# A change to a kernel

A Trainium2 kernel in raw Bass. Each change is traced through the code before it is run; then its result is given, and at the end why.

## The inputs

From the reference program:

~~~python
kernel_name = 'mk_lm_tower_d1_tok_ids256_r4_0626ef'
~~~

The reference program's inputs, by name, type and shape:

~~~text
x: int32 [8, 256]
L0_tok_emb: float32 [50257, 64]
L0_tok_W: float32 [64, 64, 9]
L0_tok_b: float32 [64]
L0_attn_W_ih_0: float32 [256, 64]
L0_attn_W_hh_0: float32 [256, 256]
L0_attn_b_ih_0: float32 [256]
L0_attn_b_hh_0: float32 [256]
L0_attn_W_ih_1: float32 [256, 256]
L0_attn_W_hh_1: float32 [256, 256]
L0_attn_b_ih_1: float32 [256]
L0_attn_b_hh_1: float32 [256]
L0_attn_fc_w: float32 [64, 256]
L0_attn_fc_b: float32 [64]
L0_ffn_router_w: float32 [8, 64]
L0_ffn_w1: float32 [8, 64, 64]
L0_ffn_b1: float32 [8, 64]
L0_ffn_w2: float32 [8, 64, 64]
L0_ffn_b2: float32 [8, 64]
~~~

## The kernel

This version passes the check below.

~~~python
import concourse.bass as bass
from concourse import mybir
from contextlib import ExitStack
F32 = mybir.dt.float32
BF16 = mybir.dt.bfloat16
I32 = mybir.dt.int32
U32 = mybir.dt.uint32
ALU = mybir.AluOpType
ACT = mybir.ActivationFunctionType
AX = mybir.AxisListType
BATCH, TIME = 8, 256
VOCAB, D, TAPS = 50257, 64, 9
HID = 256
EXPERTS = 8
HALO = TAPS // 2
PAD = 2 * HALO
STEPS = 16
TOK = STEPS * BATCH
TILES = TIME // STEPS
SUB = 8
LAG = SUB + 2
PARTS = 3
KT = HID // 128
WIN = TAPS * D
FT = (WIN + 127) // 128
PAIRS = EXPERTS // 2
EPS = 1e-5
def hi(ap):
    return ap.bitcast(BF16)[..., 1::2]
def build(nc, ids, table, conv_w, conv_b, wih0, whh0, bih0, bhh0, wih1, whh1, bih1, bhh1,
          fc_w, fc_b, router, w1, b1, w2, b2, ident, sel, expert_no, out):
    out_v = out.rearrange("b t d -> t b d")
    with ExitStack() as ctx:
        def sb(name, shape, dt=F32):
            return ctx.enter_context(nc.sbuf_tensor(name, shape, dt))
        def bank(name):
            return ctx.enter_context(nc.psum_tensor(name, [128, 512], F32))
        def sem(name):
            return ctx.enter_context(nc.semaphore(name))
        whh_sb = [sb(f"whh{l}", [128, PARTS, KT * HID]) for l in range(2)]
        wih1_sb = sb("wih1_sb", [128, KT * HID])
        wih0_sb = sb("wih0_sb", [D + 1, HID])
        bias1 = sb("bias1", [1, PARTS, HID])
        b_tmp = sb("b_tmp", [D + 1, HID])
        b1_tmp = sb("b1_tmp", [1, HID])
        conv_sb = sb("conv_sb", [128, FT, D])
        fc_sb = sb("fc_sb", [128, KT, D])
        conv_bias = sb("conv_bias", [D, 1])
        fc_bias = sb("fc_bias", [D, 1])
        router_sb = sb("router_sb", [D, EXPERTS])
        w1_sb = sb("w1_sb", [D + 1, EXPERTS * D])
        w2_sb = sb("w2_sb", [128, PAIRS, D])
        b2_sb = sb("b2_sb", [EXPERTS, D])
        id_sb = sb("id_sb", [128, 128])
        sel_f = sb("sel_f", [PARTS * EXPERTS, PAIRS * 128])
        sel_sb = sb("sel_sb", [PARTS * EXPERTS, PAIRS * 128], BF16)
        eno_sb = sb("eno_sb", [128, EXPERTS])
        ones = sb("ones", [1, SUB * BATCH], BF16)
        zeros = sb("zeros", [128, 128], BF16)
        half_neg = sb("half_neg", [128, 1])
        warm = sb("warm", [1, 1])
        ids_sb = sb("ids_sb", [TOK, TILES], I32)
        start_f = sb("start_f", [TOK, TILES])
        start_row = sb("start_row", [TOK, TILES], U32)
        row_now = sb("row_now", [TOK, 1], U32)
        window = sb("window", [TOK, WIN])
        winT = sb("winT", [128, FT, TOK])
        convT = sb("convT", [D, TOK])
        h_now = sb("h_now", [TOK, D])
        h_all = sb("h_all", [TOK, TILES * D])
        stats1, mv1, ve1, rs1 = sb("stats1", [TOK, 6]), sb("mv1", [TOK, 2]), sb("ve1", [TOK, 1]), sb("rs1", [TOK, 1])
        stats2, mv2, ve2, rs2 = sb("stats2", [TOK, 6]), sb("mv2", [TOK, 2]), sb("ve2", [TOK, 1]), sb("rs2", [TOK, 1])
        xn = sb("xn", [TOK, D + 1])
        xT = sb("xT", [D + 1, STEPS * BATCH])
        hid = [sb(f"hid{l}", [128, STEPS, KT, PARTS, BATCH]) for l in range(2)]
        z = [sb(f"z{l}", [128, KT, BATCH]) for l in range(2)]
        fcT = sb("fcT", [D, TOK])
        h2 = sb("h2", [TOK, D])
        xn2 = sb("xn2", [TOK, D + 1])
        x2T = sb("x2T", [D + 1, TOK])
        hx = sb("hx", [TOK, D])
        top = sb("top", [TOK, 8])
        top_i = sb("top_i", [TOK, 8], U32)
        top_f = sb("top_f", [TOK, 2])
        gap = sb("gap", [TOK, 2])
        rw = sb("rw", [TOK, 2])
        share = sb("share", [TOK, 2])
        c1 = sb("c1", [TOK, EXPERTS])
        c2 = sb("c2", [TOK, EXPERTS])
        comb = sb("comb", [TOK, PARTS, EXPERTS])
        combT = sb("combT", [PARTS * EXPERTS, TOK])
        act = sb("act", [128, PAIRS, TOK])
        actc = sb("actc", [128, PAIRS, TOK])
        yT = sb("yT", [D, TOK])
        o_sb = sb("o_sb", [TOK, D])
        pre = [[bank(f"pre{l}{j}") for j in range(2)] for l in range(2)]
        bank_t, bank_a, bank_f, bank_u = bank("bank_t"), bank("bank_a"), bank("bank_f"), bank("bank_u")
        pre_v = [[p[:, 0:KT * SUB * 24].rearrange("p (m s c) -> p m s c", m=KT, s=SUB) for p in pl] for pl in pre]
        winT_ps = bank_t[:, :].rearrange("p (f t) -> p f t", t=TOK)
        cb_ps = winT_ps
        win4_ps, convT_ps = bank_a[0:64, 0:128], bank_a[0:D, 128:256]
        h_ps, xT_ps = bank_a[:, 256:256 + D], bank_a[0:D + 1, 320:448]
        fcT_ps, h2_ps, x2T_ps = bank_f[0:D, 0:128], bank_f[:, 128:128 + D], bank_f[0:D + 1, 192:320]
        logit_ps, combT_ps = bank_f[:, 320:328], bank_f[0:24, 336:464]
        u_ps = bank_u[:, :].rearrange("p (e t) -> p e t", t=TOK)
        yT_ps, y_ps = bank_u[0:D, 0:128], bank_u[:, 128:128 + D]
        ld_ids, ld_rnn0, ld_rnn1, ld_conv, ld_moe, ld_misc, ld_bias = (
            sem(n) for n in ("ld_ids", "ld_rnn0", "ld_rnn1", "ld_conv", "ld_moe", "ld_misc", "ld_bias"))
        init_done, split0, split1, split_own, moe_ready, starts_ready = (
            sem(n) for n in ("init_done", "split0", "split1", "split_own", "moe_ready", "starts_ready"))
        prod_done = [sem("prod_done0"), sem("prod_done1")]
        sum_done = [sem("sum_done0"), sem("sum_done1")]
        tanh_done = [sem("tanh_done0"), sem("tanh_done1")]
        rest_done = [sem("rest_done0"), sem("rest_done1")]
        state_ready = [sem("state_ready0"), sem("state_ready1")]
        (gathered, win_t, win_sb, conv_done, conv_sb_done, h_t, h_sb, st1a, st1, var1, rs1_done, xn_done,
         xT_t, xT_sb) = (sem(n) for n in (
             "gathered", "win_t", "win_sb", "conv_done", "conv_sb_done", "h_t", "h_sb", "st1a", "st1", "var1",
             "rs1_done", "xn_done", "xT_t", "xT_sb"))
        (fc_done, fc_sb_done, h2_t, h2_done, st2a, st2, var2, rs2_done, xn2_done, x2T_t, x2T_sb, logit_done, hx_done,
         top_done, topi_done, gap_done, rw_done, c12, comb_hi, comb_rest, comb_done, combT_t, combT_sb,
         u_done, cb_done, index_done, act_done, actc_done, y_done, yT_sb, y_t, o_done, stored) = (sem(n) for n in (
             "fc_done", "fc_sb_done", "h2_t", "h2_done", "st2a", "st2", "var2", "rs2_done", "xn2_done", "x2T_t", "x2T_sb",
             "logit_done", "hx_done", "top_done", "topi_done", "gap_done", "rw_done", "c12", "comb_hi",
             "comb_rest", "comb_done", "combT_t", "combT_sb", "u_done", "cb_done", "index_done", "act_done", "actc_done",
             "y_done", "yT_sb", "y_t", "o_done", "stored"))
        h_saved, share_done = sem("h_saved"), sem("share_done")
        block = ctx.enter_context(nc.Block())
        FULL = dict(gather=True, l0=True, l1_old=True, l1_new=True, a=True, f1=True, f2=True)
        def only(**k):
            return {**dict.fromkeys(FULL, False), **k}
        FIRST = [(-1, only(a=True, gather=True)), (0, only(l0=True, l1_new=True, a=True, gather=True)),
                 (1, {**FULL, "f2": False}), (2, FULL)]
        LAST = [(TILES - 2, {**FULL, "gather": False}), (TILES - 1, {**FULL, "a": False, "gather": False}), (TILES, only(l1_old=True, f1=True, f2=True)),
                (TILES + 1, only(f2=True))]
        LOOP = (3, TILES - 2)
        def periods(eng, body):
            for i, has in FIRST:
                body(i, has)
            with eng.Fori(*LOOP) as i:
                body(i, FULL)
            for i, has in LAST:
                body(i, has)
        def reach(eng, semaphore, value):
            if isinstance(value, int) and value <= 0:
                return
            eng.wait_ge(semaphore, value)
        def waits_apart(eng, *waits):
            waits = [(semaphore, v if isinstance(v, int) else eng.to_reg(v)) for semaphore, v in waits]
            eng.wait_ge(init_done, 6)
            for semaphore, value in waits:
                reach(eng, semaphore, value)
        def l1_here(has, s):
            return has["l1_old"] if s < LAG else has["l1_new"]
        @block.sync
        def _(sp):
            sp.dma_start(ids_sb[:], ids).then_inc(ld_ids, 16)
            sp.dma_start(id_sb[:], ident).then_inc(ld_conv, 16)
            sp.dma_start(wih0_sb[0:D, :], wih0).then_inc(ld_bias, 16)
            sp.dma_start(wih0_sb[D:D + 1, :], bih0).then_inc(ld_bias, 16)
            sp.dma_start(b_tmp[D:D + 1, :], bhh0).then_inc(ld_bias, 16)
            sp.dma_start(whh_sb[0][:, 0, :].rearrange("p (k m) -> p k m", k=KT),
                         whh0.rearrange("(k p) m -> p k m", p=128)).then_inc(ld_rnn0, 16)
            sp.dma_start(wih1_sb[:].rearrange("p (k m) -> p k m", k=KT),
                         wih1.rearrange("(k p) m -> p k m", p=128)).then_inc(ld_rnn1, 16)
            sp.dma_start(whh_sb[1][:, 0, :].rearrange("p (k m) -> p k m", k=KT),
                         whh1.rearrange("(k p) m -> p k m", p=128)).then_inc(ld_rnn1, 16)
            sp.dma_start(bias1[0:1, 0, :], bih1).then_inc(ld_rnn1, 16)
            sp.dma_start(b1_tmp[:], bhh1).then_inc(ld_rnn1, 16)
            sp.dma_start(w1_sb[0:D, :], w1).then_inc(ld_moe, 16)
            sp.dma_start(w1_sb[D:D + 1, :], b1).then_inc(ld_moe, 16)
            sp.dma_start(w2_sb[:], w2.rearrange("(g p) d -> p g d", p=128)).then_inc(ld_moe, 16)
            sp.dma_start(b2_sb[:], b2).then_inc(ld_moe, 16)
            sp.dma_start(router_sb[:], router).then_inc(ld_moe, 16)
            sp.dma_start(sel_f[:], sel).then_inc(ld_moe, 16)
            sp.dma_start(eno_sb[:], expert_no).then_inc(ld_moe, 16)
            def store(t):
                sp.wait_ge(o_done, t + 1)
                sp.dma_start(out_v[bass.ds(t * STEPS, STEPS), :, :], o_sb[:]).then_inc(stored, 16)
            with sp.Fori(0, TILES) as t:
                store(t)
            sp.wait_ge(stored, 16 * TILES)
        @block.gpsimd
        def _(pool):
            nc.gpsimd.memset(half_neg[:], -0.5).then_inc(init_done, 1)
            nc.gpsimd.memset(xn[:, D:D + 1], 1.0).then_inc(init_done, 1)
            nc.gpsimd.memset(xn2[:, D:D + 1], 1.0).then_inc(init_done, 1)
            pool.wait_ge(init_done, 6)
            pool.wait_ge(starts_ready, 1)
            def gather(t):
                reach(pool, win_t, t)
                reach(pool, gathered, 16 * t)
                nc.gpsimd.tensor_copy(row_now[:], start_row[:, bass.ds(t, 1)])
                pool.drain()
                pool.indirect_dma_start(out=window[:, :], out_offset=None, in_=table,
                                        in_offset=bass.IndirectOffsetOnAxis(ap=row_now[:, 0:1], axis=0)
                                        ).then_inc(gathered, 16)
            gather(0)
            def body(i, has):
                if has["f2"]:
                    t = i - 2
                    pool.wait_ge(top_done, t + 1)
                    reach(pool, rw_done, t)
                    nc.gpsimd.tensor_tensor(gap[:, 0:1], top[:, 0:1], top[:, 1:2], ALU.subtract)
                    nc.gpsimd.tensor_tensor(gap[:, 1:2], top[:, 1:2], top[:, 0:1], ALU.subtract).then_inc(gap_done, 1)
                    waits_apart(pool, (topi_done, t + 1), (rw_done, t + 1))
                    nc.gpsimd.tensor_scalar(share[:], rw[:], 0.5, 0.5, ALU.mult, ALU.add).then_inc(share_done, 1)
                    waits_apart(pool, (share_done, t + 1))
                    nc.gpsimd.tensor_scalar(c1[:], eno_sb[:], top_f[:, 0:1], share[:, 0:1], ALU.is_equal, ALU.mult)
                    nc.gpsimd.tensor_scalar(c2[:], eno_sb[:], top_f[:, 1:2], share[:, 1:2], ALU.is_equal, ALU.mult).then_inc(c12, 1)
                    pool.wait_ge(c12, t + 1)
                    reach(pool, combT_t, t)
                    nc.gpsimd.tensor_tensor(comb[:, 0, :], c1[:], c2[:], ALU.add).then_inc(comb_hi, 1)
                if has["gather"]:
                    gather(i + 2)
                if has["a"]:
                    t = i + 1
                    pool.wait_ge(h_sb, t + 1)
                    nc.gpsimd.tensor_copy(h_all[:, bass.ds(t * D, D)], h_now[:]).then_inc(h_saved, 1)
                    waits_apart(pool, (st1, t + 1))
                    nc.gpsimd.tensor_scalar(ve1[:], mv1[:, 1:2], EPS, None, ALU.add).then_inc(var1, 1)
                    pool.wait_ge(var1, t + 1)
                    nc.gpsimd.tensor_tensor(rs1[:], ve1[:], half_neg[:], ALU.pow).then_inc(rs1_done, 1)
                    waits_apart(pool, (xT_t, t), (rs1_done, t + 1))
                    nc.gpsimd.tensor_scalar(xn[:, 0:D], h_now[:], mv1[:, 0:1], rs1[:], ALU.subtract, ALU.mult).then_inc(xn_done, 1)
                if has["f1"]:
                    t = i - 1
                    waits_apart(pool, (st2, t + 1))
                    nc.gpsimd.tensor_scalar(ve2[:], mv2[:, 1:2], EPS, None, ALU.add).then_inc(var2, 1)
                    pool.wait_ge(var2, t + 1)
                    nc.gpsimd.tensor_tensor(rs2[:], ve2[:], half_neg[:], ALU.pow).then_inc(rs2_done, 1)
                    waits_apart(pool, (x2T_t, t), (rs2_done, t + 1))
                    nc.gpsimd.tensor_scalar(xn2[:, 0:D], h2[:], mv2[:, 0:1], rs2[:], ALU.subtract, ALU.mult).then_inc(xn2_done, 1)
                    pool.wait_ge(xn2_done, t + 1)
                    reach(pool, o_done, t)
                    nc.gpsimd.tensor_tensor(hx[:], h2[:], xn2[:, 0:D], ALU.add).then_inc(hx_done, 1)
            periods(pool, body)
        @block.scalar
        def _(ac):
            ac.dma_start(conv_sb[:, 0:FT - 1, :], conv_w[0:(FT - 1) * 128, :].rearrange("(f p) d -> p f d", p=128)).then_inc(ld_conv, 16)
            ac.dma_start(conv_sb[0:WIN - (FT - 1) * 128, FT - 1, :], conv_w[(FT - 1) * 128:WIN, :]).then_inc(ld_conv, 16)
            ac.dma_start(fc_sb[:], fc_w.rearrange("(k p) d -> p k d", p=128)).then_inc(ld_conv, 16)
            ac.dma_start(conv_bias[:], conv_b).then_inc(ld_misc, 16)
            ac.dma_start(fc_bias[:], fc_b).then_inc(ld_misc, 16)
            ac.wait_ge(init_done, 6)
            nc.scalar.activation(warm[:], half_neg[0:1, :], ACT.Gelu)
            ac.wait_ge(ld_misc, 32)
            def tanh(l, i, s, slot):
                ac.wait_ge(sum_done[l], 16 * i + (s + 1 - LAG * l))
                nc.scalar.activation(hid[l][:, slot, :, 0, :], z[l][:], ACT.Tanh).then_inc(tanh_done[l], 1)
            def filler(i, has, s, b):
                at = (s, b)
                if has["a"]:
                    t = i + 1
                    if at == (4, 1):
                        ac.wait_ge(win_t, t + 1)
                        nc.scalar.copy(winT[:, 0:2, :], winT_ps[:, 0:2, :]).then_inc(win_sb, 1)
                    if at == (5, 0):
                        nc.scalar.copy(winT[:, 2:4, :], winT_ps[:, 2:4, :]).then_inc(win_sb, 1)
                    if at == (5, 1):
                        nc.scalar.copy(winT[0:64, 4, :], win4_ps).then_inc(win_sb, 1)
                    if at == (7, 0):
                        ac.wait_ge(conv_done, t + 1)
                        nc.scalar.activation(convT[:], convT_ps, ACT.Identity, bias=conv_bias[:]).then_inc(conv_sb_done, 1)
                    if at == (8, 0):
                        ac.wait_ge(h_t, t + 1)
                        reach(ac, xn_done, t)
                        nc.scalar.copy(h_now[:], h_ps).then_inc(h_sb, 1)
                    if at == (12, 1):
                        ac.wait_ge(xT_t, t + 1)
                        nc.scalar.copy(xT[:], xT_ps).then_inc(xT_sb, 1)
                if has["f1"]:
                    t = i - 1
                    if at == (11, 0):
                        ac.wait_ge(fc_done, t + 1)
                        nc.scalar.activation(fcT[:], fcT_ps, ACT.Identity, bias=fc_bias[:]).then_inc(fc_sb_done, 1)
                if has["f2"]:
                    t = i - 2
                    if at == (0, 0):
                        ac.wait_ge(x2T_t, t + 1)
                        nc.scalar.copy(x2T[:], x2T_ps).then_inc(x2T_sb, 1)
                    if at == (4, 0):
                        ac.wait_ge(gap_done, t + 1)
                        reach(ac, share_done, t)
                        nc.scalar.activation(rw[:], gap[:], ACT.Tanh, scale=0.5).then_inc(rw_done, 1)
                    if at in ((6, 0), (6, 1), (7, 1), (8, 1)):
                        g = ((6, 0), (6, 1), (7, 1), (8, 1)).index(at)
                        if g == 0:
                            ac.wait_ge(u_done, t + 1)
                        nc.scalar.activation(act[:, g, :], u_ps[:, g, :], ACT.Gelu).then_inc(act_done, 1)
                    if at == (9, 0):
                        ac.wait_ge(combT_t, t + 1)
                        nc.scalar.copy(combT[:], combT_ps).then_inc(combT_sb, 1)
                    if at == (14, 0):
                        ac.wait_ge(y_done, t + 1)
                        nc.scalar.copy(yT[:], yT_ps).then_inc(yT_sb, 1)
            def body(i, has):
                for s in range(STEPS):
                    if has["l0"]:
                        tanh(0, i, s, s)
                    filler(i, has, s, 0)
                    if l1_here(has, s):
                        tanh(1, i, s, (s - LAG) % STEPS)
                    filler(i, has, s, 1)
            periods(ac, body)
        @block.vector
        def _(dve):
            for l in range(2):
                nc.vector.memset(hid[l][:, STEPS - 1], 0.0).then_inc(init_done, 1)
            nc.vector.memset(zeros[:], 0.0)
            nc.vector.memset(ones[:], 1.0).then_inc(init_done, 1)
            dve.wait_ge(ld_ids, 16)
            nc.vector.tensor_scalar(start_f[:], ids_sb[:], float(-HALO), float(VOCAB - 1 + HALO), ALU.max, ALU.min).then_inc(split_own, 1)
            dve.wait_ge(split_own, 1)
            nc.vector.tensor_scalar(start_row[:], start_f[:], float(PAD - HALO), None, ALU.add).then_inc(starts_ready, 1)
            own = [1]
            def split(w, done):
                for p in (1, 2):
                    ins = nc.vector.tensor_tensor(w[:, p, :], w[:, p - 1, :], hi(w[:, p - 1, :]), ALU.subtract)
                    if p == 1:
                        own[0] += 1
                        ins.then_inc(split_own, 1)
                        dve.wait_ge(split_own, own[0])
                ins.then_inc(done, 1)
            dve.wait_ge(ld_bias, 48)
            nc.vector.tensor_tensor(wih0_sb[D:D + 1, :], wih0_sb[D:D + 1, :], b_tmp[D:D + 1, :], ALU.add).then_inc(split_own, 1)
            own[0] += 1
            dve.wait_ge(ld_rnn0, 16)
            split(whh_sb[0], split0)
            def prepare_late():
                dve.wait_ge(ld_rnn1, 64)
                nc.vector.tensor_tensor(bias1[:, 0, :], bias1[:, 0, :], b1_tmp[:], ALU.add).then_inc(split_own, 1)
                own[0] += 1
                dve.wait_ge(split_own, own[0])
                split(bias1, split1)
                split(whh_sb[1], split1)
                dve.wait_ge(ld_moe, 16 * 7)
                nc.vector.tensor_copy(sel_sb[:], sel_f[:]).then_inc(moe_ready, 1)
            def count(l, i, s):
                return 16 * i + (s + 1 - LAG * l)
            def add_groups(l, i, s, slot):
                dve.wait_ge(prod_done[l], count(l, i, s))
                nc.vector.tensor_reduce(
                    z[l][:], pre_v[l][slot // SUB][:, :, slot % SUB, :].rearrange("p m (c b) -> p m b c", c=PARTS),
                    axis=AX.X, op=ALU.add).then_inc(sum_done[l], 1)
            def split_state(l, i, s, slot, second):
                h = hid[l][:, slot]
                if not second:
                    dve.wait_ge(tanh_done[l], count(l, i, s))
                    nc.vector.tensor_tensor(h[:, :, 1, :], h[:, :, 0, :], hi(h[:, :, 0, :]), ALU.subtract).then_inc(rest_done[l], 1)
                else:
                    dve.wait_ge(rest_done[l], count(l, i, s))
                    nc.vector.tensor_tensor(h[:, :, 2, :], h[:, :, 1, :], hi(h[:, :, 1, :]), ALU.subtract).then_inc(state_ready[l], 1)
            def filler(i, has, s, b):
                at = (s, b)
                if has["a"]:
                    t = i + 1
                    if at == (9, 0):
                        dve.wait_ge(h_sb, t + 1)
                        reach(dve, xn_done, t)
                        nc.vector.bn_stats(stats1[:], h_now[:]).then_inc(st1a, 1)
                    if at == (9, 1):
                        waits_apart(dve, (st1a, t + 1))
                        nc.vector.bn_aggr(mv1[:], stats1[:]).then_inc(st1, 1)
                if has["f1"]:
                    t = i - 1
                    if at == (12, 1):
                        dve.wait_ge(h2_t, t + 1)
                        reach(dve, hx_done, t)
                        dve.wait_ge(h_saved, t + 1)
                        nc.vector.tensor_tensor(h2[:], h2_ps, h_all[:, bass.ds(t * D, D)], ALU.add).then_inc(h2_done, 1)
                    if at == (13, 0):
                        dve.wait_ge(h2_done, t + 1)
                        nc.vector.bn_stats(stats2[:], h2[:]).then_inc(st2a, 1)
                    if at == (13, 1):
                        waits_apart(dve, (st2a, t + 1))
                        nc.vector.bn_aggr(mv2[:], stats2[:]).then_inc(st2, 1)
                if has["f2"]:
                    t = i - 2
                    if at == (2, 1):
                        waits_apart(dve, (logit_done, t + 1))
                        nc.vector.max(top[:], logit_ps).then_inc(top_done, 1)
                    if at == (3, 0):
                        waits_apart(dve, (top_done, t + 1))
                        nc.vector.max_index(top_i[:], top[:], logit_ps).then_inc(index_done, 1)
                    if at == (3, 1):
                        dve.wait_ge(index_done, t + 1)
                        nc.vector.tensor_copy(top_f[:], top_i[:, 0:2]).then_inc(topi_done, 1)
                    if at == (6, 0):
                        dve.wait_ge(comb_hi, t + 1)
                        nc.vector.tensor_tensor(comb[:, 1, :], comb[:, 0, :], hi(comb[:, 0, :]), ALU.subtract).then_inc(comb_rest, 1)
                    if at == (6, 1):
                        dve.wait_ge(comb_rest, t + 1)
                        nc.vector.tensor_tensor(comb[:, 2, :], comb[:, 1, :], hi(comb[:, 1, :]), ALU.subtract).then_inc(comb_done, 1)
                    g = 2 * s + b - 21
                    if 0 <= g < PAIRS:
                        dve.wait_ge(act_done, PAIRS * t + (g + 1))
                        dve.wait_ge(cb_done, t + 1)
                        nc.vector.tensor_tensor(actc[:, g, :], act[:, g, :], cb_ps[:, g, :], ALU.mult).then_inc(actc_done, 1)
                    if at == (15, 0):
                        dve.wait_ge(y_t, t + 1)
                        dve.wait_ge(hx_done, t + 1)
                        reach(dve, stored, 16 * t)
                        nc.vector.tensor_tensor(o_sb[:], y_ps, hx[:], ALU.add).then_inc(o_done, 1)
            def body(i, has):
                for s in range(STEPS):
                    slot1 = (s - LAG) % STEPS
                    if has["l0"]:
                        add_groups(0, i, s, s)
                    if l1_here(has, s - 1):
                        split_state(1, i, s - 1, (slot1 - 1) % STEPS, 1)
                    filler(i, has, s, 0)
                    if has["l0"]:
                        split_state(0, i, s, s, 0)
                        split_state(0, i, s, s, 1)
                    if l1_here(has, s):
                        add_groups(1, i, s, slot1)
                    filler(i, has, s, 1)
                    if l1_here(has, s):
                        split_state(1, i, s, slot1, 0)
                if isinstance(i, int) and i == -1:
                    prepare_late()
            periods(dve, body)
        @block.tensor
        def _(pe):
            mm = nc.tensor.matmul
            pe.wait_ge(init_done, 6)
            for banks in pre:
                for p in banks:
                    mm(p[:, KT * SUB * 24:KT * SUB * 24 + 128], zeros[:], zeros[:], start=True, stop=True)
            pe.wait_ge(ld_conv, 64)
            def recurrent(l, i, s, slot):
                reach(pe, state_ready[l], 16 * i + (s - LAG * l))
                prev = (slot - 1) % STEPS
                for k in range(KT):
                    moving = hi(hid[l][:, prev, k].rearrange("p c b -> p (c b)"))
                    for m in range(KT):
                        for p in range(PARTS):
                            w = hi(whh_sb[l][:, p, k * HID + m * 128:k * HID + m * 128 + 128])
                            last = mm(pre_v[l][slot // SUB][:, m, slot % SUB, :], w, moving,
                                      start=False, stop=(k == KT - 1 and p == PARTS - 1), skip_group_check=True)
                last.then_inc(prod_done[l], 1)
            def input0(j, m):
                mm(pre_v[0][j][:, m, :, 0:BATCH], wih0_sb[:, m * 128:m * 128 + 128],
                   xT[:, j * SUB * BATCH:(j + 1) * SUB * BATCH], start=(m == 0), stop=False, skip_group_check=True)
            def input1(j, m, k):
                dst = pre_v[1][j][:, m, :, 0:BATCH]
                mm(dst, wih1_sb[:, k * HID + m * 128:k * HID + m * 128 + 128],
                   hid[0][:, j * SUB:(j + 1) * SUB, k, 0, :], start=(m == 0 and k == 0), stop=False, skip_group_check=True)
                if k == KT - 1:
                    for p in range(PARTS):
                        mm(dst, hi(bias1[:, p, m * 128:m * 128 + 128]),
                           ones[:].rearrange("p (s b) -> p s b", b=BATCH), start=False, stop=False, skip_group_check=True)
            def fc(i, j):
                for k in range(KT):
                    last = mm(fcT_ps[:, j * SUB * BATCH:(j + 1) * SUB * BATCH], fc_sb[:, k, :],
                              hid[1][:, j * SUB:(j + 1) * SUB, k, 0, :],
                              start=(k == 0), stop=(k == KT - 1), skip_group_check=True)
                return last
            def filler(i, has, s, b):
                w = 2 * s + b
                at = (s, b)
                if w < 4 and has["l1_old"]:
                    if isinstance(i, int) and i == TILES and w == 0:
                        pe.wait_ge(state_ready[0], 16 * TILES)
                    input1(1, w // 2, w % 2)
                if 16 <= w < 20 and has["l1_new"]:
                    if isinstance(i, int) and i == 0 and w == 16:
                        pe.wait_ge(split1, 2)
                    if w == 16:
                        pe.wait_ge(state_ready[0], 16 * i + SUB)
                    input1(0, w // 2 - 8, w % 2)
                if at == (2, 1) and has["l0"]:
                    input0(1, 0)
                if at == (5, 1) and has["l0"]:
                    input0(1, 1)
                if has["a"]:
                    t = i + 1
                    f = 2 * (w - 6)
                    if 0 <= f < FT:
                        if f == 0:
                            pe.wait_ge(gathered, 16 * (t + 1))
                        for f in range(f, min(f + 2, FT)):
                            rows = min(128, WIN - f * 128)
                            dst = winT_ps[:, f, :] if f < FT - 1 else win4_ps
                            last = nc.tensor.transpose(dst, window[:, f * 128:f * 128 + rows], id_sb[:])
                        if f == FT - 1:
                            last.then_inc(win_t, 1)
                    f = 2 * (w - 12)
                    if 0 <= f < FT:
                        if f == 0:
                            pe.wait_ge(win_sb, 3 * (t + 1))
                        for f in range(f, min(f + 2, FT)):
                            rows = min(128, WIN - f * 128)
                            last = mm(convT_ps, conv_sb[0:rows, f, :], winT[0:rows, f, :], start=(f == 0), stop=(f == FT - 1))
                        if f == FT - 1:
                            last.then_inc(conv_done, 1)
                    if at == (7, 1):
                        waits_apart(pe, (conv_sb_done, t + 1))
                        nc.tensor.transpose(h_ps, convT[:], id_sb[0:D, 0:D]).then_inc(h_t, 1)
                    if at == (12, 0):
                        pe.wait_ge(xn_done, t + 1)
                        nc.tensor.transpose(xT_ps, xn[:], id_sb[:]).then_inc(xT_t, 1)
                    if at == (14, 0):
                        pe.wait_ge(xT_sb, t + 1)
                        if isinstance(i, int) and i == -1:
                            pe.wait_ge(split_own, 2)
                            pe.wait_ge(split0, 1)
                        input0(0, 0)
                    if at == (15, 0):
                        input0(0, 1)
                if has["f1"]:
                    t = i - 1
                    if at == (4, 0):
                        reach(pe, index_done, i - 1)
                        fc(i, 0)
                    if at == (10, 1):
                        pe.wait_ge(state_ready[1], 16 * (t + 1))
                        fc(i, 1).then_inc(fc_done, 1)
                    if at == (11, 1):
                        waits_apart(pe, (fc_sb_done, t + 1))
                        nc.tensor.transpose(h2_ps, fcT[:], id_sb[0:D, 0:D]).then_inc(h2_t, 1)
                    if at == (15, 1):
                        pe.wait_ge(xn2_done, t + 1)
                        nc.tensor.transpose(x2T_ps, xn2[:], id_sb[:]).then_inc(x2T_t, 1)
                if has["f2"]:
                    t = i - 2
                    if at == (2, 0):
                        pe.wait_ge(x2T_sb, t + 1)
                        if isinstance(i, int) and i == 2:
                            pe.wait_ge(ld_moe, 16 * 7)
                            pe.wait_ge(moe_ready, 1)
                        mm(logit_ps, x2T[0:D, :], router_sb[:], start=True, stop=True).then_inc(logit_done, 1)
                    if w in (9, 10):
                        if w == 9:
                            reach(pe, o_done, t)
                        for g in range(2 * (w - 9), 2 * (w - 9) + 2):
                            last = mm(u_ps[:, g, :], w1_sb[:, g * 128:(g + 1) * 128], x2T[:], start=True, stop=True)
                        if w == 10:
                            last.then_inc(u_done, 1)
                    if at == (7, 0):
                        pe.wait_ge(comb_done, t + 1)
                        nc.tensor.transpose(combT_ps, comb[:].rearrange("p c e -> p (c e)"), id_sb[:]).then_inc(combT_t, 1)
                    if at == (10, 0):
                        pe.wait_ge(combT_sb, t + 1)
                        for g in range(PAIRS):
                            last = mm(cb_ps[:, g, :], sel_sb[:, g * 128:(g + 1) * 128], hi(combT[:]), start=True, stop=True)
                        last.then_inc(cb_done, 1)
                    if w in (25, 26):
                        if w == 25:
                            pe.wait_ge(actc_done, PAIRS * (t + 1))
                        for g in range(2 * (w - 25), 2 * (w - 25) + 2):
                            mm(yT_ps, w2_sb[:, g, :], actc[:, g, :], start=(g == 0), stop=False)
                    if w == 27:
                        mm(yT_ps, b2_sb[:], combT[0:EXPERTS, :], start=False, stop=True).then_inc(y_done, 1)
                    if at == (14, 1):
                        waits_apart(pe, (yT_sb, t + 1))
                        nc.tensor.transpose(y_ps, yT[:], id_sb[0:D, 0:D]).then_inc(y_t, 1)
            def keep_clock(l, slot, n):
                dst = pre[l][1 - slot // SUB][:, KT * SUB * 24:KT * SUB * 24 + 128]
                for _ in range(n):
                    mm(dst, hi(whh_sb[l][:, 0, 0:128]), zeros[:], start=False, stop=False, skip_group_check=True)
            def body(i, has):
                for s in range(STEPS):
                    slot1 = (s - LAG) % STEPS
                    if has["l0"]:
                        recurrent(0, i, s, s)
                    filler(i, has, s, 0)
                    if has["l0"]:
                        keep_clock(0, s, 4 if 2 * s not in () else 0)
                    if l1_here(has, s):
                        recurrent(1, i, s, slot1)
                    filler(i, has, s, 1)
                    if l1_here(has, s):
                        keep_clock(1, slot1, 3 if 2 * s + 1 not in () else 0)
            periods(pe, body)
_NAMES = ["ids", "table", "conv_w", "conv_b", "wih0", "whh0", "bih0", "bhh0", "wih1", "whh1", "bih1", "bhh1",
          "fc_w", "fc_b", "router", "w1", "b1", "w2", "b2", "ident", "sel", "expert_no"]
def kernel(**inputs):
    import numpy as np
    import concourse.bacc as bacc
    from concourse.bass_utils import run_bass_kernel_spmd
    v = {k: np.asarray(a) for k, a in inputs.items()}
    emb = v["L0_tok_emb"]
    selector = np.zeros((PARTS, EXPERTS, PAIRS, 2, D), np.float32)
    for e in range(EXPERTS):
        selector[:, e, e // 2, e % 2, :] = 1.0
    a = {
        "ids": v["x"].T.reshape(TILES, TOK).T,
        "table": np.concatenate([np.repeat(emb[:1], PAD, 0), emb, np.repeat(emb[-1:], PAD, 0)]),
        "conv_w": v["L0_tok_W"].transpose(2, 1, 0).reshape(WIN, D),
        "conv_b": v["L0_tok_b"].reshape(D, 1),
        "wih0": v["L0_attn_W_ih_0"].T, "whh0": v["L0_attn_W_hh_0"].T,
        "bih0": v["L0_attn_b_ih_0"].reshape(1, HID), "bhh0": v["L0_attn_b_hh_0"].reshape(1, HID),
        "wih1": v["L0_attn_W_ih_1"].T, "whh1": v["L0_attn_W_hh_1"].T,
        "bih1": v["L0_attn_b_ih_1"].reshape(1, HID), "bhh1": v["L0_attn_b_hh_1"].reshape(1, HID),
        "fc_w": v["L0_attn_fc_w"].T, "fc_b": v["L0_attn_fc_b"].reshape(D, 1),
        "router": v["L0_ffn_router_w"].T,
        "w1": v["L0_ffn_w1"].transpose(1, 0, 2).reshape(D, EXPERTS * D), "b1": v["L0_ffn_b1"].reshape(1, EXPERTS * D),
        "w2": v["L0_ffn_w2"].reshape(EXPERTS * D, D), "b2": v["L0_ffn_b2"],
        "ident": np.eye(128, dtype=np.float32),
        "sel": selector.reshape(PARTS * EXPERTS, PAIRS * 128),
        "expert_no": np.tile(np.arange(EXPERTS, dtype=np.float32), (TOK, 1)),
    }
    nc = bacc.Bacc("TRN2", target_bir_lowering=False, num_devices=1)
    arrays, args = {}, []
    for name in _NAMES:
        x = np.ascontiguousarray(a[name])
        arrays[f"in_{name}"] = x
        args.append(nc.dram_tensor(f"in_{name}", x.shape, mybir.dt.from_np(x.dtype), kind="ExternalInput").ap())
    out = nc.dram_tensor("out", (BATCH, TIME, D), F32, kind="ExternalOutput").ap()
    build(nc, *args, out)
    r = run_bass_kernel_spmd(nc, [arrays], core_ids=[0])
    return r.results[0]["out"]
~~~

## The check

Each version is built for the chip and then run in the instruction-level simulator with its race detector on. The run must end, and the outputs must be finite and agree with the reference within bounds. A version can fail by a data race, a semaphore race, a deadlock, NaN or inf, wrong values, a read of memory that it has not written, or a refusal by the build. The simulator fills memory that was never written with NaN and refuses most reads of bytes that still belong to an earlier tile.

## Change 1, to the kernel above

~~~diff
--- before.py
+++ after.py
@@ -252,14 +252,14 @@
                 at = (s, b)
                 if has["a"]:
                     t = i + 1
-                    if at == (4, 1):
+                    if at == (3, 1):
                         ac.wait_ge(win_t, t + 1)
                         nc.scalar.copy(winT[:, 0:2, :], winT_ps[:, 0:2, :]).then_inc(win_sb, 1)
-                    if at == (5, 0):
+                    if at == (4, 0):
                         nc.scalar.copy(winT[:, 2:4, :], winT_ps[:, 2:4, :]).then_inc(win_sb, 1)
-                    if at == (5, 1):
+                    if at == (4, 1):
                         nc.scalar.copy(winT[0:64, 4, :], win4_ps).then_inc(win_sb, 1)
-                    if at == (7, 0):
+                    if at == (6, 0):
                         ac.wait_ge(conv_done, t + 1)
                         nc.scalar.activation(convT[:], convT_ps, ACT.Identity, bias=conv_bias[:]).then_inc(conv_sb_done, 1)
                     if at == (8, 0):
@@ -283,8 +283,8 @@
                         ac.wait_ge(gap_done, t + 1)
                         reach(ac, share_done, t)
                         nc.scalar.activation(rw[:], gap[:], ACT.Tanh, scale=0.5).then_inc(rw_done, 1)
-                    if at in ((6, 0), (6, 1), (7, 1), (8, 1)):
-                        g = ((6, 0), (6, 1), (7, 1), (8, 1)).index(at)
+                    if at in ((5, 0), (5, 1), (6, 1), (7, 1)):
+                        g = ((5, 0), (5, 1), (6, 1), (7, 1)).index(at)
                         if g == 0:
                             ac.wait_ge(u_done, t + 1)
                         nc.scalar.activation(act[:, g, :], u_ps[:, g, :], ACT.Gelu).then_inc(act_done, 1)
@@ -405,6 +405,8 @@
             def body(i, has):
                 for s in range(STEPS):
                     slot1 = (s - LAG) % STEPS
+                    if l1_here(has, s - 1):
+                        split_state(1, i, s - 1, (slot1 - 1) % STEPS, 0)
                     if has["l0"]:
                         add_groups(0, i, s, s)
                     if l1_here(has, s - 1):
@@ -416,8 +418,6 @@
                     if l1_here(has, s):
                         add_groups(1, i, s, slot1)
                     filler(i, has, s, 1)
-                    if l1_here(has, s):
-                        split_state(1, i, s, slot1, 0)
                 if isinstance(i, int) and i == -1:
                     prepare_late()
             periods(dve, body)
@@ -460,37 +460,34 @@
             def filler(i, has, s, b):
                 w = 2 * s + b
                 at = (s, b)
-                if w < 4 and has["l1_old"]:
+                if w in (0, 2) and has["l1_old"]:
                     if isinstance(i, int) and i == TILES and w == 0:
                         pe.wait_ge(state_ready[0], 16 * TILES)
-                    input1(1, w // 2, w % 2)
-                if 16 <= w < 20 and has["l1_new"]:
+                    for k in range(KT):
+                        input1(1, w // 2, k)
+                if w in (16, 18) and has["l1_new"]:
                     if isinstance(i, int) and i == 0 and w == 16:
                         pe.wait_ge(split1, 2)
                     if w == 16:
                         pe.wait_ge(state_ready[0], 16 * i + SUB)
-                    input1(0, w // 2 - 8, w % 2)
-                if at == (2, 1) and has["l0"]:
-                    input0(1, 0)
-                if at == (5, 1) and has["l0"]:
-                    input0(1, 1)
+                    for k in range(KT):
+                        input1(0, w // 2 - 8, k)
+                if w in (1, 3) and has["l0"]:
+                    input0(1, w // 2)
                 if has["a"]:
                     t = i + 1
-                    f = 2 * (w - 6)
-                    if 0 <= f < FT:
-                        if f == 0:
+                    if w in (5, 6):
+                        if w == 5:
                             pe.wait_ge(gathered, 16 * (t + 1))
-                        for f in range(f, min(f + 2, FT)):
+                        for f in range(0, 2) if w == 5 else range(2, FT):
                             rows = min(128, WIN - f * 128)
                             dst = winT_ps[:, f, :] if f < FT - 1 else win4_ps
                             last = nc.tensor.transpose(dst, window[:, f * 128:f * 128 + rows], id_sb[:])
                         if f == FT - 1:
                             last.then_inc(win_t, 1)
-                    f = 2 * (w - 12)
-                    if 0 <= f < FT:
-                        if f == 0:
-                            pe.wait_ge(win_sb, 3 * (t + 1))
-                        for f in range(f, min(f + 2, FT)):
+                    if w in (10, 11, 12):
+                        pe.wait_ge(win_sb, 3 * t + (w - 9))
+                        for f in {10: range(0, 2), 11: range(2, 3), 12: range(3, FT)}[w]:
                             rows = min(128, WIN - f * 128)
                             last = mm(convT_ps, conv_sb[0:rows, f, :], winT[0:rows, f, :], start=(f == 0), stop=(f == FT - 1))
                         if f == FT - 1:
@@ -511,7 +508,7 @@
                         input0(0, 1)
                 if has["f1"]:
                     t = i - 1
-                    if at == (4, 0):
+                    if at == (6, 1):
                         reach(pe, index_done, i - 1)
                         fc(i, 0)
                     if at == (10, 1):
@@ -531,12 +528,12 @@
                             pe.wait_ge(ld_moe, 16 * 7)
                             pe.wait_ge(moe_ready, 1)
                         mm(logit_ps, x2T[0:D, :], router_sb[:], start=True, stop=True).then_inc(logit_done, 1)
-                    if w in (9, 10):
+                    if w in (7, 8, 9):
+                        if w == 7:
+                            reach(pe, o_done, t)
+                        for g in {7: (0,), 8: (1, 2), 9: (3,)}[w]:
+                            last = mm(u_ps[:, g, :], w1_sb[:, g * 128:(g + 1) * 128], x2T[:], start=True, stop=True)
                         if w == 9:
-                            reach(pe, o_done, t)
-                        for g in range(2 * (w - 9), 2 * (w - 9) + 2):
-                            last = mm(u_ps[:, g, :], w1_sb[:, g * 128:(g + 1) * 128], x2T[:], start=True, stop=True)
-                        if w == 10:
                             last.then_inc(u_done, 1)
                     if at == (7, 0):
                         pe.wait_ge(comb_done, t + 1)
@@ -546,16 +543,17 @@
                         for g in range(PAIRS):
                             last = mm(cb_ps[:, g, :], sel_sb[:, g * 128:(g + 1) * 128], hi(combT[:]), start=True, stop=True)
                         last.then_inc(cb_done, 1)
-                    if w in (25, 26):
-                        if w == 25:
-                            pe.wait_ge(actc_done, PAIRS * (t + 1))
-                        for g in range(2 * (w - 25), 2 * (w - 25) + 2):
-                            mm(yT_ps, w2_sb[:, g, :], actc[:, g, :], start=(g == 0), stop=False)
-                    if w == 27:
+                    if w in (22, 24, 25, 26):
+                        g = (22, 24, 25, 26).index(w)
+                        pe.wait_ge(actc_done, PAIRS * t + (g + 1))
+                        mm(yT_ps, w2_sb[:, g, :], actc[:, g, :], start=(g == 0), stop=False)
+                    if w == 26:
                         mm(yT_ps, b2_sb[:], combT[0:EXPERTS, :], start=False, stop=True).then_inc(y_done, 1)
                     if at == (14, 1):
                         waits_apart(pe, (yT_sb, t + 1))
                         nc.tensor.transpose(y_ps, yT[:], id_sb[0:D, 0:D]).then_inc(y_t, 1)
+            FILLED = (0, 1, 2, 3, 5, 6, 7, 8, 9, 10, 11, 12, 13, 16, 18, 22, 24, 25, 26)
+            KEEP = (4, 2)
             def keep_clock(l, slot, n):
                 dst = pre[l][1 - slot // SUB][:, KT * SUB * 24:KT * SUB * 24 + 128]
                 for _ in range(n):
@@ -566,13 +564,13 @@
                     if has["l0"]:
                         recurrent(0, i, s, s)
                     filler(i, has, s, 0)
-                    if has["l0"]:
-                        keep_clock(0, s, 4 if 2 * s not in () else 0)
+                    if has["l0"] and 2 * s not in FILLED:
+                        keep_clock(0, s, KEEP[0])
                     if l1_here(has, s):
                         recurrent(1, i, s, slot1)
                     filler(i, has, s, 1)
-                    if l1_here(has, s):
-                        keep_clock(1, slot1, 3 if 2 * s + 1 not in () else 0)
+                    if l1_here(has, s) and 2 * s + 1 not in FILLED:
+                        keep_clock(1, slot1, KEEP[1])
             periods(pe, body)
 _NAMES = ["ids", "table", "conv_w", "conv_b", "wih0", "whh0", "bih0", "bhh0", "wih1", "whh1", "bih1", "bhh1",
           "fc_w", "fc_b", "router", "w1", "b1", "w2", "b2", "ident", "sel", "expert_no"]
~~~

### Trace

1. Hunks in the diff's order.
 - ACT filler: the three `winT` copies move to (3,1), (4,0), (4,1). The `convT` activation moves to (6,0) and the four Gelus to (5,0), (5,1), (6,1), (7,1). Touched: `bank_t`, `bank_a`, `bank_u`, `win_sb`, `conv_sb_done`, `act_done`.
 - DVE body: `split_state(1, ..., 0)` moves from the end of step s to the head of step s+1. Touched: `hid[1]`, `rest_done[1]`.
 - PE inputs: `input1` is grouped by m at w 0, 2, 16, 18, and `input0(1, m)` sits at w 1 and 3. Touched: the `pre` banks.
 - PE window and conv: transposes at w 5 and 6; conv products at w 10, 11, 12 with waits `3 * t + (w - 9)`. Touched: `bank_t`, `bank_a`.
 - PE `fc(i, 0)` moves to (6,1), in `bank_f`.
 - PE `u_ps` moves to w 7, 8, 9; the `yT_ps` products move to w 22, 24, 25, 26 with a wait each. Touched: `bank_u`.
 - `keep_clock` runs only outside `FILLED`, with counts 4 and 2.

2. DVE move. Is the count or the order different? At the last step of period i-1 the old call waited for 16(i-1)+(15+1-10) = 16i-10. The new call at s=0 of period i uses s-1 = -1, giving 16i+(-1+1-10) = 16i-10. The slot is (6-1)%16 = 5, the same as (15-10)%16. `l1_here(has, -1)` reads `l1_old`, true in period 1 after period 0 had `l1_new`. In period 16 the split for s=9 happens at s=10. The instruction stream on DVE is the same sequence, so this hunk changes nothing.

3. PE inputs. `input0(1, 0)` at w=1 writes `pre[0][1]`. DVE last read that bank for slot 15, and `recurrent(0, i, 0)` has waited for `state_ready[0]` 16i, which follows that read. `input1(1, ...)` at w=0 and 2 writes `pre[1][1]` while DVE reads slots 5, 6, 7 in `pre[1][0]`. `input1(0, ...)` at w=16 and 18 writes `pre[1][0]` while slots 13, 14, 15 are in the other bank. The first matmul in each bank still carries `start` (m == 0, k == 0), and m=1 follows without it.

4. Window transposes. At w=5 f takes 0, 1; at w=6 f takes 2, 3, 4 and ends at FT-1 = 4, so `win_t` rises once. ACT waits for it at (3,1), which is w=7. Could the writes at w=5 hit `cb_ps` while DVE reads it? PE has waited at w=26 for `actc_done` 4t+4, which closes it.

5. Conv products, data first. For t=0 the waits are `win_sb` 1, 2, 3. f 0 and 1 need copy 1; f 2 needs copy 2; f 3 and 4 need copies 2 and 3. The bytes of `winT` that are read are always present. `conv_done` rises at w=12, and ACT at (6,0) waits for it. No cycle appears: the copies sit at ACT (3,1) to (4,1), before anything that needs w=10.

6. Conv products, banks. The destination is `convT_ps` = `bank_a[0:D, 128:256]`, and the third copy reads `win4_ps` = `bank_a[0:64, 0:128]`: same bank, same partitions 0-63, two quadrants. The old line `pe.wait_ge(win_sb, 3 * (t + 1))` held every conv product until the third copy was done. Now w=10 waits only for 3t+1 and w=11 only for 3t+2. Does another line order the products of f 0, 1, 2 after copy 3?

7. Period i=-1, t=0: `l0` and both `l1` flags are false, so PE has no `recurrent` and ACT has no `tanh`. PE at w=10 passes when `win_sb` = 1 and writes `bank_a`; at w=11 it passes when `win_sb` = 2 and issues the f=2 product into `bank_a`. The increment to 2 comes from copy 2, and ACT's very next instruction is `nc.scalar.copy(winT[0:64, 4, :], win4_ps)`, which has no wait. So the f=2 write and the ACT read of one bank start off the same event. Nothing makes PE wait for copy 3 before w=12.

8. Middle period, i=5, t=6. At w=10 PE has passed `recurrent(0, 5, 5)`, which waits for `state_ready[0]` 16*5+5 = 85. That follows `tanh(0, 5, 4)`, which precedes copy 3 in ACT order. At w=11 `recurrent(1, 5, 5)` needs `state_ready[1]` 16*5+(5-10) = 75, the layer-1 state of s=4; it follows `tanh(1, 5, 4)`, issued just before filler (4,1). Copy 3 comes after that tanh, so it is still not covered. The last trip with `a`, i=14, has the same shape.

9. Does it count when the columns are disjoint? The Trainium skill's page "PSUM — Partial Sum Buffer" says a TensorE write and a ScalarE read in one bank and one quadrant at once collide whichever columns they touch, and that semaphores must guard by bank and quadrant. The kernel follows that elsewhere: `reach(pe, index_done, i - 1)` keeps `fc` off `bank_f` while `logit_ps` is read, and `keep_clock` picks `1 - slot // SUB`.

10. `fc(i, 0)` at (6,1). Its wait for `index_done` i-1 travels with it. `combT_ps` is written at w=14 after it, and ACT's read of that is awaited at (10,0) before `fc(i, 1)`. `hid[1]` slots 0 to 7 are complete by s=2 and slot 0 is rewritten only at s=10.

11. `u_ps` at w 7, 8, 9: g runs 0; 1, 2; 3. `u_done` rises at w=9 and ACT waits at (5,0). The `o_done` t wait is kept at w=7. `yT_ps` at w=22 waits for `actc_done` 4t+1 only; could Gelus g 1 to 3 still be reading `bank_u`? PE waited at w=20 for `combT_sb`, incremented by ACT at (9,0) after the last Gelu at (7,1), and ScalarE is strict FIFO. Even period 17, with only `f2`, is covered. The b2 product after g=3 at w=26 ends the group.

12. Skipped `keep_clock` calls only drop products with `zeros`; no semaphore goes with them. Every wait is still reachable, so no hang is expected, and no value is read before it is written.

13. Weighing: the only open fault is in `bank_a`, between conv products of f 0 to 2 on PE and the read of `win4_ps` on ACT. It is met first in period -1, at w=10 or 11, and recurs in every period with `a`. The values would otherwise be right. The forecast is a race report on a PSUM bank conflict.

Verdict before the run: it fails with a data race (chance of passing: 8 in 100).

### Result

The version failed with a data race.

~~~text
PsumBankConflict: PSUM bank conflict (core 0): PE WRITE(bank_a) and the earlier Activation READ(bank_a) both use PSUM bank 5, partitions 0-31, and nothing orders them: the earlier instruction is Activation instruction #9 and engine PE is only synchronized with Activation instructions through #7.
Prior Instruction I-397 : ACT TensorCopy out=[dt.float32@winT_set+512:[[640, 64], [1, 128]]] in=[dt.float32@bank_a_set:[[512, 64], [1, 128]]]  update:S[win_sb]++1
Current Instruction I-2541 :  PE Matmult wait:S[win_sb]>=1 out=[dt.float32@bank_a_set+128:[[512, 64], [1, 128]]] in=[dt.float32@winT_set:[[640, 128], [1, 128]], dt.float32@conv_sb_set:[[320, 128], [1, 64]]] start_tensor_calc=True stop_tensor_calc=False tile_size=(128, 64) tile_position=(0, 0) 
~~~

## Trying a fix

Steps 6 to 8 found it: Activation #9 is the `win4_ps` copy, I-397, #7 the first copy, and I-2541 the w=10 product admitted by `win_sb` >= 1. Copying `win4_ps` first keeps staggered products yet orders `bank_a`; restoring the full wait would lose that stagger.

~~~diff
--- before.py
+++ after.py
@@ -255,9 +255,9 @@
                     if at == (3, 1):
                         ac.wait_ge(win_t, t + 1)
+                        nc.scalar.copy(winT[0:64, 4, :], win4_ps).then_inc(win_sb, 1)
+                    if at == (4, 0):
                         nc.scalar.copy(winT[:, 0:2, :], winT_ps[:, 0:2, :]).then_inc(win_sb, 1)
-                    if at == (4, 0):
+                    if at == (4, 1):
                         nc.scalar.copy(winT[:, 2:4, :], winT_ps[:, 2:4, :]).then_inc(win_sb, 1)
-                    if at == (4, 1):
-                        nc.scalar.copy(winT[0:64, 4, :], win4_ps).then_inc(win_sb, 1)
                     if at == (6, 0):
                         ac.wait_ge(conv_done, t + 1)
@@ -487,5 +487,5 @@
                             last.then_inc(win_t, 1)
                     if w in (10, 11, 12):
-                        pe.wait_ge(win_sb, 3 * t + (w - 9))
+                        pe.wait_ge(win_sb, 3 * t + min(w - 8, 3))
                         for f in {10: range(0, 2), 11: range(2, 3), 12: range(3, FT)}[w]:
                             rows = min(128, WIN - f * 128)
~~~

The waits become 3t+2, 3t+3 and 3t+3. The first covers the `win4_ps` read and the copy for f 0 and 1; the second covers f 2 and 3. ACT's remaining copy then reads only `bank_t`, which PE next writes at w=20. All copies precede w=10 in the schedule, so no waiting cycle is added. A second conflict among the moved products, hidden by the first, remains the main risk. Chance of passing: 88 in 100.

The patched version passed the check.

The run confirms the order within the simulator; the patched version was not run on a chip. It cures the fault. It gives up part of the stagger: w=10 awaits two copies and w=11 all three. Neither hunk ran alone. "which PE next writes at w=20" holds only in periods with `f2`; in periods -1, 0 and 1 the next `bank_t` write is the following period's w=5, also after all three copies.

## Why change 1 failed

Before the change, `pe.wait_ge(win_sb, 3 * (t + 1))` ahead of the first product protected the `win4_ps` read. The deciding rule, in the Trainium skill's page "PSUM — Partial Sum Buffer", keeps two engines apart by bank and quadrant, even at disjoint columns. On a chip the two accesses could overlap; for that the page gives PSUM_COLLISION, status 1004 and mostly wrong data for the reader. Not run on a chip.

The trace in hindsight. The forecast was right in kind and place. Steps 6 and 7 decided it, and the message reports the w=10 product of step 7. Step 8's values 85 and 75 recount correctly, and neither state wait covers the third copy. Step 9 supplied the rule that disjoint columns do not help. The pass of the patched version shows no second fault within the simulator.

To carry over. When one full wait before a group of matmuls is split into partial counts, check for each matmul not only that its inputs are ready but that every other engine's access to its destination PSUM bank and quadrant is ordered against it, by the count awaited or by another wait, as `combT_sb` does in step 11.
